# A change to a kernel

A Trainium2 kernel in raw Bass. Each change is traced through the code before it is run; then its result is given, and at the end why.

## The inputs

From the reference program:

~~~python
kernel_name = 'mk_lm_tower_d1_tok_ids512_r4_4382d6'
~~~

The reference program's inputs, by name, type and shape:

~~~text
x: int32 [2, 1024]
L0_tok_emb_weight: float32 [125, 128]
L0_tok_conv_weight: float32 [128, 1, 2]
L0_attn_w_qkv: float32 [1536, 128]
L0_attn_u_qkv: float32 [128]
L0_attn_sigma_qkv: float32 []
L0_attn_w_out: float32 [128, 512]
L0_attn_b_out: float32 [128]
L0_attn_u_out: float32 [512]
L0_attn_sigma_out: float32 []
L0_attn_temperature: float32 []
L0_ffn_controller: float32 [128, 16, 4]
L0_ffn_f1: float32 [128, 16, 4, 32]
L0_ffn_f2: float32 [16, 4, 32, 128]
~~~

## The kernel

This version passes the check below. Parts that the changes do not touch are left out, as marked.

~~~python
import numpy as np
from contextlib import ExitStack
import concourse.bass as bass
from concourse import mybir
F32 = mybir.dt.float32
F32R = mybir.dt.float32r
BF16 = mybir.dt.bfloat16
I32 = mybir.dt.int32
# ... lines 9 to 15 stand in the diff
H, DH = 8, 64
NT = SEQ // P
TILES = B * NT
# ... lines 19 to 22 left out
CW = 2 * P
HALF = SEQ // 2
GROUP = 16
ES = 64
F = 32
PAIRS = B * SEQ // (2 * GROUP)
GROUPS = 2 * PAIRS
PPT = PAIRS // TILES
NK = ES * F // P
QMAX = 127.0
ROUND = 12582912.0
NEG = -3.0e38
# ... lines 35 to 41 stand in the diff
            return ctx.enter_context(nc.sbuf_tensor(name, shape, dt))
        def sem(name):
# ... lines 44 to 49 stand in the diff
        ones = sb("ones", [P, P])
# ... lines 51 to 54 left out
        emb_sb = sb("emb_sb", [P, D])
        conv_sb = sb("conv_sb", [P, 2, D])
        quant = sb("quant", [P, 3 * D])
        table = sb("table", [P, 2, D])
        qs = sb("qs", [P, 8])
        wv_sb = sb("wv_sb", [P, H * DH])
        wo_sb = sb("wo_sb", [P, H // 2, D])
# ... lines 62 to 67 stand in the diff
        x2 = sb("x2", [P, TILES, D])
        x2t = sb("x2t", [P, B * SEQ])
        xt = sb("xt", [P, SEQ])
# ... lines 71 to 73 left out
        q_st = sb("q_st", [P, 2, SEQ], F32R)
        k_hi = sb("k_hi", [P, 2, SEQ], F32R)
        k_lo = sb("k_lo", [P, 2, SEQ], F32R)
        v_all = sb("v_all", [P, NT, H, P], F32R)
        v_slot = sb("v_slot", [P, 2, NT, P], F32R)
# ... lines 79 to 84 left out
        arena = sb("arena", [P, 8 * SEQ])
# ... lines 86 to 90 left out
        one_hot = [probs_flat[:, 2 * SEQ * b:2 * SEQ * b + SEQ + 1] for b in range(B)]
        x2_flat = x2[:, :, :].rearrange("p t d -> p (t d)")
        tok_sb = [x2_flat[:, SEQ * b:SEQ * (b + 1)].bitcast(I32) for b in range(B)]
# ... lines 94 to 104 stand in the diff
        o_pair = arena[:, 6 * SEQ:8 * SEQ].rearrange("p (s n) -> p s n", s=2)
        inter_p = arena[:, :].rearrange("p (j d) -> p j d", d=D)
        v_flat = v_all[:, :, :, :].rearrange("p t h c -> p (t h c)").bitcast(F32)
# ... lines 108 to 114 left out
        logits = arena[:, 0:SEQ]
        wait_passed = sem("wait_passed")
# ... lines 117 to 124 stand in the diff
        setup_pe = sem("setup_pe")
        setup_act = sem("setup_act")
        setup_pool = sem("setup_pool")
        one_hot_ready = sem("one_hot_ready")
        h_mm = sem("h_mm")
        h_ready = sem("h_ready")
# ... lines 131 to 137 left out
        xt_done = sem("xt_done")
# ... lines 139 to 144 stand in the diff
        work_mm = sem("work_mm")
        work_hi = sem("work_hi")
        work_read = sem("work_read")
# ... lines 148 to 183 left out
        N_CONST = 14
        def wait_apart(engine, semaphore, value):
            engine.wait_ge(semaphore, value)
            engine.sem_inc(wait_passed, 1)
# ... lines 188 to 194 stand in the diff
        LAST = {**SUM, (1, 3): "t0", (1, 5): "t1", (1, 7): "l0"}
        PAIR_WORK = [FIRST, MID, MID, SWITCH, AGAIN, MID, MID, LAST, {}]
# ... lines 197 to 207 stand in the diff
        def transposes_bank(t, a, drain):
            return 2 * (t - 1) + a if drain and t > 0 else TRANS + a
        def int_bank(c, q):
            return 4 * ((c + 1) % 2) + q
        def int_parts(c, q):
            experts = inter_t.rearrange("p j (u e) -> p e j u", u=2)
            return (experts[:, 16 * c + q:16 * c + 16:4, :, :],
# ... lines 215 to 221 stand in the diff
                self.index = p + i
                self.step0 = 2 * SPH * p + 2 * SPH * i
                self.chunk0 = 2 * CPH * p + 2 * CPH * i
                self.head_pair = p + i % 4
# ... lines 226 to 232 stand in the diff
                return self.use(*next(x for x in self.work if self.work[x] == kind))
            def high(self, k, t):
# ... lines 235 to 245 left out
        def _(pool):
# ... lines 247 to 267 left out
            pool.wait_ge(const_ready, count[0])
            const(pool.affine_select(out=quad[:, :], in_=quad[:, :], compare_op=ALU.is_ge, fill=0.0,
# ... lines 270 to 282 stand in the diff
                pool.tensor_tensor(rstd[:, tiles], rstd[:, tiles], powers[:, 0:tiles.stop - tiles.start], ALU.pow
# ... lines 284 to 286 left out
            pool.wait_ge(setup_dve, SETUP_RATIO)
            pool.tensor_tensor(norm_sb[:, 26:28], norm_sb[:, 24:26], powers[:, 2 * NT:2 * NT + 2],
                               ALU.pow).then_inc(setup_pool, 1)
            def add_bias(b):
# ... lines 291 to 298 stand in the diff
                pool.wait_ge(x2_done, 4 * j + 4)
                pool.tensor_copy(quarter(x2_hi, j), x2[:, 4 * j:4 * j + 4, :]).then_inc(x2_hi_done, 1)
# ... lines 301 to 317 left out
            def divide(pair):
                for k in range(2):
                    for t in range(SPH):
# ... lines 321 to 328 left out
                        if k == 1 and t < 2 and pair.i > 0:
# ... lines 330 to 332 left out
                            half = slice(t * HALF, (t + 1) * HALF)
                            pool.tensor_tensor(o_pair[:, 0, half], o_pair[:, 0, half], o_pair[:, 1, half],
                                               ALU.add).then_inc(o_summed, 1)
                        if (k, t) == (1, 4) and pair.i == 7:
                            pool.wait_ge(scores_ready, B * SPB - SPH)
# ... lines 338 to 343 stand in the diff
            pool.wait_ge(work_mm, Pair(7).use_of("l0"))
# ... lines 345 to 354 left out
        def _(sp):
            sp.dma_start(emb_sb[0:VOCAB, :], emb).then_inc(tables_loaded, 16)
# ... lines 357 to 363 stand in the diff
                             ).then_inc(w_loaded, 16)
            def head_part(k, which):
                rows = slice(DH * k, DH * (k + 1))
                for part in range(2):
                    half = slice(DH * part, DH * (part + 1))
                    for dst, w, low in ((q_st, 0, part), (k_hi, 1, 0), (k_lo, 1, 1)):
                        if w == which:
                            sp.dma_start(dst[half, k, :].bitcast(F32), pair_qk[rows, w, low, :]
                                         ).then_inc(qk_loaded[k], 16)
            def head_qk(k):
                head_part(k, 0)
                head_part(k, 1)
# ... lines 376 to 398 stand in the diff
                    sp.dma_start(o_pair[side, part, :], o_slot[DH * part:DH * (part + 1), k, :]
                                 ).then_inc(o_moved[k], 16)
# ... lines 401 to 415 stand in the diff
                    wait_apart(sp, work_mm, pair.use_of("k1"))
                    weights(pair.head_pair + 2)
                    wait_apart(sp, qk_split, 4 * pair.index + 4)
                    wait_apart(sp, scores_ready, pair.step0 + SPH)
# ... lines 420 to 433 left out
        def _(pe):
            def embed(c):
                b, bank = c // 2, c if c < 2 else WORK
                for t in range(4 * (c % 2), 4 * (c % 2) + 4):
                    dst = ps[:, bank, (t % 4) * P:(t % 4 + 1) * P]
                    pe.matmul(dst, one_hot[b][:, t * P:(t + 1) * P], table[:, 0, :], start=True, stop=False)
# ... lines 440 to 460 stand in the diff
                if t % 4 == 3:
# ... lines 462 to 492 stand in the diff
                own = t // 4
                for c in (1 - own, own):
                    bank = ps[:, SCORES + 2 * (t % 2) + c, :]
                    q = q_st[:, k, t * P:(t + 1) * P]
                    half = slice(c * HALF, (c + 1) * HALF)
# ... lines 498 to 502 left out
            def transposes(n, t, a, bank, begins):
# ... lines 504 to 508 left out
                for q in range(4):
                    col = (4 * a + q) * P
# ... lines 511 to 522 stand in the diff
                        ins = pe.matmul(ps[:, PV_BANK, 0:CW], v_slot[:, slot, jt, :], src[:, c_local % 2, jt, :],
                                        start=jt == 0 and src is pt_hi, stop=jt == NT - 1 and src is pt_lo)
                if quarter == 3:
                    ins.then_inc(pv_done, 1)
            def lagging(pair, k, t, drain=False):
                n = pair.step0 + k * SPH + t
                fresh = pair.i == 0 and k == 0
                tr = not (fresh and t < T_LAG) and not (drain and t >= T_LAG)
                late = t - PV_LAG - (t % 2 == 0)
                pv = not (fresh and late < 0) and not (drain and late >= 0)
# ... lines 533 to 550 stand in the diff
                    ins = pe.matmul(ps[u * ES:(u + 1) * ES, bank, :], ctrl_sb[:, :],
                                    x2_pairs[:, b * PAIRS // 2:(b + 1) * PAIRS // 2, u, :], start=True, stop=True)
                return ins
            def project_output(src, weights, c, bank):
                for j in range(4):
                    tile = 4 * c + j
                    ins = pe.matmul(ps[:, bank, j * P:(j + 1) * P], src[:, tile * P:(tile + 1) * P], weights,
                                    start=True, stop=True)
                return ins
            def work(pair, k, t):
# ... lines 561 to 578 stand in the diff
                    if kind[0] == "x":
                        pe.wait_ge(xhat_done, 2 * NT)
# ... lines 581 to 677 left out
            for i in range(TILES):
# ... lines 679 to 683 left out
                for j in range(PPT):
                    ins = pe.matmul(ps[32 * j:32 * (j + 1), i % 4, 0:D], perm[:, PPT * i + j, :],
                                    inter_p[:, PPT * i + j, :], start=True, stop=True, tile_position=(0, 32 * j))
# ... lines 687 to 718 stand in the diff
                if which == 0:
                    return act.activation(dst, ps[:, WORK, :], ACT.Copy, scale=q_scale)
                return act.activation(dst, ps[:, WORK, :], ACT.Copy)
# ... lines 722 to 744 stand in the diff
                    high_values(int(kind[1]), WORK).then_inc(work_hi, 1)
                elif kind[0] == "e":
                    tiles = slice(4 * int(kind[1]), 4 * int(kind[1]) + 4)
                    act.activation(h_sb[:, tiles, :], ps[:, WORK, :].rearrange("p (t d) -> p t d", d=D),
                                   ACT.Relu).then_inc(h_ready, 1)
# ... lines 750 to 781 left out
            def exponentials(pair, k, t):
                n = pair.step0 + k * SPH + t
                act.wait_ge(max_done, n + 1)
                if not (pair.i == 0 and k == 0 and t < 4):
                    act.wait_ge(pt_ready, 2 * n - 6)
                act.activation(probs[:, t % 4, :].rearrange("p (a c) -> p a c", a=2),
                               ps[:, SCORES + 2 * (t % 2):SCORES + 2 * (t % 2) + 2, :], ACT.Exp,
                               bias=neg_max[:, t % 4:t % 4 + 1],
                               accum_out=row_sum[:, t % 4:t % 4 + 1]).then_inc(exp_done, 1)
            def pair_steps(pair):
# ... lines 792 to 800 stand in the diff
                    act.wait_ge(taken_mm, i + 1)
                    act.activation(taken[:, :, 8 * i:8 * i + 8].rearrange("p e g -> p g e"),
                                   ps[:, TAKEN + i % 4, :].rearrange("p (g e) -> p g e", e=ES),
                                   ACT.Copy).then_inc(taken_done, 1)
# ... lines 805 to 811 stand in the diff
                               ).then_inc(x2t_done, 1)
# ... lines 813 to 828 left out
        def _(dve):
            count = [0]
            def link(ins):
                count[0] += 1
                ins.then_inc(setup_dve, 1)
                dve.wait_ge(setup_dve, count[0])
            link(dve.memset(qs[:, :], 0.0))
# ... lines 836 to 857 stand in the diff
                dve.memset(one_hot[b][:, 0:1], 0.0).then_inc(one_hot_ready, 1)
# ... lines 859 to 870 stand in the diff
                first, end = NORMS[g]
                for t in range(first, end):
                    dve.wait_ge(stat_done, TILES_BEFORE[g] + t - first + 1)
                    ins = dve.bn_aggr(mv[:, t, :], stats[:, t, :])
                ins.then_inc(setup_norm, 1)
                dve.wait_ge(setup_norm, g + 1)
                dve.tensor_scalar(rstd[:, first:end], mv[:, first:end, 1], EPS, None, ALU.add).then_inc(aggr_done, 1)
            def normalise_tile(t, dst, done):
                dve.tensor_scalar(dst, h_sb[:, t, :], mv[:, t, 0:1], rstd[:, t:t + 1],
                                  ALU.subtract, ALU.mult).then_inc(done, 1)
            for g in range(2):
                dve.wait_ge(h_ready, g + 1)
# ... lines 883 to 930 stand in the diff
            def break_ties(b, bank):
                return dve.tensor_tensor(of_batch(logit, b), ps[:, bank, :].rearrange("p (j t) -> p j t", t=GROUP),
                                         tie[:, :].unsqueeze(1).broadcast_to([P, PAIRS // 2, GROUP]), ALU.add)
            def largest(b):
                dve.tensor_reduce(of_batch(group_max, b), of_batch(logit, b), AXX, ALU.max).then_inc(choose, 1)
# ... lines 936 to 973 left out
            def work(pair, k, t):
# ... lines 975 to 977 left out
                if kind[0] == "s":
                    dve.wait_ge(work_mm, pair.use(k, t))
# ... lines 980 to 990 stand in the diff
                fresh = pair.i == 0 and k == 0
                if (fresh and t < T_LAG) or (drain and t >= T_LAG):
# ... lines 993 to 1005 left out
            def maxima(pair, k, t):
                n = pair.step0 + k * SPH + t
                dve.wait_ge(scores_ready, n + 1)
                dve.tensor_reduce(neg_max[:, t % 4:t % 4 + 1],
                                  ps[:, SCORES + 2 * (t % 2):SCORES + 2 * (t % 2) + 2, :].rearrange(
                                      "p a c -> p (a c)"), AXX, ALU.max, negate=True).then_inc(max_done, 1)
            def pair_steps(pair):
                for k in range(2):
                    for t in range(SPH):
                        maxima(pair, k, t)
# ... lines 1016 to 1021 stand in the diff
                        if pair.i == 0:
# ... lines 1023 to 1066 left out
                    dve.tensor_copy(*int_parts(c, q)).then_inc(int_right, 1)
# ... lines 1068 to 1076 stand in the diff
    import concourse.bacc as bacc
    from concourse.bass_utils import run_bass_kernel_spmd
    a = {k: np.asarray(v) for k, v in inputs.items()}
# ... lines 1080 to 1098 stand in the diff
        "b_out": a["L0_attn_b_out"].reshape(1, D),
        "controller": a["L0_ffn_controller"].reshape(D, ES),
# ... lines 1101 to 1113 left out
~~~

## The check

Each version is built for the chip and then run in the instruction-level simulator with its race detector on. The run must end, and the outputs must be finite and agree with the reference within bounds. A version can fail by a data race, a semaphore race, a deadlock, NaN or inf, wrong values, a read of memory that it has not written, or a refusal by the build. The simulator fills memory that was never written with NaN and refuses most reads of bytes that still belong to an earlier tile. The race detector takes semaphore waits and drains, with what follows from them, as order. Queue order serves between TensorE's matmuls and transposes, except in the row-tile case below; on another engine it does not order a compute instruction's write after an earlier compute instruction's read, whatever the distance. It also counts as data races, when nothing orders them, two engines on one PSUM bank and 32-partition quadrant, reads included; two matmuls from different row tiles of one tiling mode into one bank and quadrant; and two Pool instructions in which different Q7 cores both read or both write the same 16 partitions, the cores being counted from each operand's start partition. A wait on an engine's compute instruction covers its earlier compute instructions. Most reads of SBUF or PSUM bytes last written under another tensor's name are refused, padding included.

## Change 1, to the kernel above

~~~diff
--- before.py
+++ after.py
@@ -9,7 +9,6 @@
 ALU = mybir.AluOpType
 ACT = mybir.ActivationFunctionType
 AXX = mybir.AxisListType.X
-MAX_OVER_PARTITIONS = bass.bass_isa.ReduceOp.max
 P = 128
 B, SEQ, D = 2, 1024, 128
 VOCAB = 125
@@ -35,7 +34,7 @@
 EPS = 1e-5
 TIE = 1e-6 / (GROUP - 1)
 T_LAG, PV_LAG = 3, 5
-def layer_kernel(nc, tok, emb, conv, w_pairs, wv, wqkv_rows, u_qkv, wo_pairs, wo_twice, wo_rows, u_out,
+def layer_kernel(nc, tok, emb, conv, w_pairs, w_twice, wv, wqkv_rows, u_cols, wo_pairs, wo_twice, wo_rows,
                  sigma_qkv, sigma_out, temperature, b_out, controller, f1, f2, out):
     with ExitStack() as ctx:
         def sb(name, shape, dt=F32):
@@ -44,6 +43,7 @@
             return ctx.enter_context(nc.semaphore(name))
         ps = ctx.enter_context(nc.psum_tensor("ps", [P, 8, 512], F32))
         SCORES, TRANS, PV_BANK, WORK = 0, 4, 6, 7
+        top, v_ps, u2_ps, square_ps = ps[:, 2, 0:VOCAB], ps[:, 3, 0:13], ps[:, WORK, 0:5], ps[:, 3, 0:4]
         ident = sb("ident", [P, P])
         ident_b = sb("ident_b", [P, P], BF16)
         neg_diag = sb("neg_diag", [P, P], BF16)
@@ -62,6 +62,7 @@
         wo_last = sb("wo_last", [P, 2, D])
         sig = sb("sig", [P, 3])
         norm_sb = sb("norm_sb", [P, 32])
+        u_sb = sb("u_sb", [P, 1 + H // 2])
         w_slot = sb("w_slot", [P, 2, P])
         b_sb = sb("b_sb", [P, D])
         h_sb = sb("h_sb", [P, TILES, D])
@@ -94,11 +95,10 @@
         hidden = probs_flat[:, 0:2 * SEQ].rearrange("p (k g) -> p k g", g=GROUPS)
         result = probs_flat[:, 2 * SEQ:4 * SEQ].rearrange("p (t d) -> p t d", d=D)
         perm = x2t[:, :].rearrange("p (j t) -> p j t", t=2 * GROUP)
-        wu_sb = arena[:, 0:12 * P].rearrange("p (t d) -> p t d", d=D)
+        wt_sb = arena[:, 0:8 * P].rearrange("p (i w c) -> p i w c", w=2, c=P)
         wr_sb = arena[:, 12 * P:24 * P].rearrange("p (t d) -> p t d", d=D)
         wor_sb = arena[:, 24 * P:24 * P + H * DH]
-        wou_sb = arena[:, 28 * P:28 * P + H * DH]
-        uo_row, u_row = xt[:, 0:H * DH], xt[:, H * DH:H * DH + D]
+        twice_sb = arena[:, 28 * P:32 * P].rearrange("p (w k c) -> p w k c", w=2, k=2)
         x_hat = [arena[:, 4 * SEQ:5 * SEQ].rearrange("p (t d) -> p t d", d=D), x2[:, NT:TILES, :]]
         pair_qk = arena[:, 0:4 * SEQ].rearrange("p (w l n) -> p w l n", w=2, l=2)
         o_slot = arena[:, 4 * SEQ:6 * SEQ].rearrange("p (s n) -> p s n", s=2)
@@ -117,8 +117,11 @@
         const_ready = sem("const_ready")
         tok_loaded = [sem(f"tok_loaded{b}") for b in range(B)]
         tables_loaded = sem("tables_loaded")
-        wqkv_loaded = sem("wqkv_loaded")
-        wout_loaded = sem("wout_loaded")
+        wt_loaded = sem("wt_loaded")
+        proj_loaded = sem("proj_loaded")
+        twice_loaded = sem("twice_loaded")
+        rows_loaded = sem("rows_loaded")
+        sig_loaded = sem("sig_loaded")
         attn_loaded = sem("attn_loaded")
         ffn_loaded = sem("ffn_loaded")
         setup_dve = sem("setup_dve")
@@ -139,6 +142,9 @@
         v_mm = sem("v_mm")
         v_hi_done = sem("v_hi_done")
         v_lo_done = sem("v_lo_done")
+        first_mm = sem("first_mm")
+        first_hi = sem("first_hi")
+        first_lo = sem("first_lo")
         w_loaded = sem("w_loaded")
         qk_loaded = [sem(f"qk_loaded{i}") for i in range(2)]
         vs_loaded = [sem(f"vs_loaded{i}") for i in range(2)]
@@ -188,7 +194,8 @@
         SUM = {(1, 2): "s0", (1, 4): "s1"}
         QK = {(0, 3): "q0", (0, 5): "q1", (0, 7): "k0", (1, 1): "k1"}
         MID = {**QK, **SUM}
-        FIRST = {(0, 0): "e2", (0, 1): "e3", **QK}
+        FIRST = {(0, 0): "e2", (0, 1): "e3", (0, 4): "dk0", (0, 5): "dk1", (0, 6): "dq0", (0, 7): "dq1",
+                 (1, 1): "q0", (1, 2): "q1", (1, 3): "k0", (1, 4): "k1"}
         SWITCH = {(0, 0): "x0", (0, 1): "x1", (0, 2): "q0", (0, 3): "q1", (0, 5): "k0", (0, 7): "k1",
                   (1, 0): "v0", (1, 1): "v1", (1, 3): "v2", (1, 5): "v3", (1, 6): "v4", (1, 7): "v5", **SUM}
         AGAIN = {(0, 0): "v6", (0, 1): "v7", **MID}
@@ -197,11 +204,11 @@
         def order(work):
             return sorted(work)
         def highs(work):
-            return [x for x in order(work) if work[x][0] == "v"]
+            return [x for x in order(work) if work[x][0] in "dv"]
         def splits(work):
             return [x for x in order(work) if work[x][0] in "qk"]
-        USES = [4 + sum(len(w) for w in PAIR_WORK[:i]) for i in range(9)]
-        HIGHS = [4 + sum(len(highs(w)) for w in PAIR_WORK[:i]) for i in range(9)]
+        USES = [sum(len(w) for w in PAIR_WORK[:i]) for i in range(9)]
+        HIGHS = [sum(len(highs(w)) for w in PAIR_WORK[:i]) for i in range(9)]
         NORMS = [(0, 4), (4, 8), (8, 16), (0, 8), (8, 12), (12, 16)]
         TILES_BEFORE = [sum(b - a for a, b in NORMS[:g]) for g in range(len(NORMS))]
         LAST_OUTPUTS = [(0, 0, WORK), (0, 1, TRANS), (1, 0, TRANS + 1), (1, 1, WORK)]
@@ -215,7 +222,8 @@
                     ps[:, int_bank(c, q), :].rearrange("p (k j u) -> p k j u", k=4, u=2))
         CHOICES = (0, 1, PV_BANK, WORK)
         TAKEN = 2
-        SETUP_QK = {"k0": WORK, "k1": 0, "q0": 1, "q1": 2}
+        FIRST_HEAD = {"dk0": WORK, "dk1": TRANS, "dq0": 2, "dq1": TRANS + 1}
+        FIRST_VALUES = [PV_BANK, TRANS, TRANS + 1, PV_BANK, TRANS, TRANS + 1, PV_BANK, WORK]
         class Pair:
             def __init__(self, i, p=0):
                 self.work, self.b, self.i = PAIR_WORK[i], i // 4, i
@@ -226,7 +234,7 @@
                 self.head = 2 * p + 2 * (i % 4)
                 self.uses = len(MID) * p + USES[i]
                 self.highs = HIGHS[i]
-                self.slot_loads = 16 * p + 16 * (i + 1)
+                self.slot_loads = 16 * p + 16 * i
             def use(self, k, t):
                 return self.uses + order(self.work).index((k, t)) + 1
             def use_of(self, kind):
@@ -270,13 +278,6 @@
                                      base=31, pattern=[[32, 4]], channel_multiplier=-1))
             const(pool.tensor_scalar(tie[:, :], tie[:, :], TIE, 1.0, ALU.mult, ALU.mult))
             assert count[0] == N_CONST
-            pool.wait_ge(setup_dve, 3)
-            pool.partition_all_reduce(qs[:, 1:2], qs[:, 0:1], P, MAX_OVER_PARTITIONS).then_inc(setup_pool, 1)
-            pool.wait_ge(wqkv_loaded, 32)
-            pool.tensor_tensor(wu_sb, wr_sb, u_row.unsqueeze(1).broadcast_to([P, 12, D]), ALU.mult
-                               ).then_inc(setup_pool, 1)
-            pool.wait_ge(wout_loaded, 16 * 5)
-            pool.tensor_tensor(wou_sb, wor_sb, uo_row, ALU.mult).then_inc(setup_pool, 1)
             def deviations(g):
                 tiles = slice(*NORMS[g])
                 pool.wait_ge(aggr_done, g + 1)
@@ -291,8 +292,6 @@
                 pool.wait_ge(xhat_done, NT * (b + 1))
                 pool.tensor_tensor(h_sb[:, b * NT:(b + 1) * NT, :], h_sb[:, b * NT:(b + 1) * NT, :],
                                    b_sb[:, :].unsqueeze(1).broadcast_to([P, NT, D]), ALU.add).then_inc(bias_added, 1)
-            pool.wait_ge(attn_loaded, 64)
-            add_bias(0)
             def quarter(parts, j):
                 return parts[j // 2][:, 4 * (j % 2):4 * (j % 2) + 4, :]
             def token_high(j):
@@ -338,6 +337,9 @@
                             token_high(0)
                         if (k, t) == (1, 5) and pair.i == 7:
                             token_high(1)
+                        if (k, t) == (1, 5) and pair.i == 0:
+                            pool.wait_ge(attn_loaded, 32)
+                            add_bias(0)
                         if (k, t) == (1, 7) and pair.i == 0:
                             add_bias(1)
             run_pairs(pool, divide)
@@ -357,7 +359,7 @@
             sp.dma_start(conv_sb[0:VOCAB, :, :].rearrange("p k d -> p (k d)"),
                          conv.rearrange("(o k) d -> o (k d)", o=1).partition_broadcast(VOCAB)
                          ).then_inc(tables_loaded, 16)
-            for b in range(B):
+            def tokens(b):
                 sp.dma_start(tok_sb[b], tok[b:b + 1, :].partition_broadcast(P)).then_inc(tok_loaded[b], 16)
             def weights(index):
                 sp.dma_start(w_slot[:, :, :].rearrange("p w c -> p (w c)"), w_pairs[index, :, :]
@@ -376,23 +378,20 @@
             def head_v(h, k):
                 sp.dma_start(v_slot[:, k, :, :].bitcast(F32), v_all[:, :, h, :].bitcast(F32)
                              ).then_inc(vs_loaded[k], 16)
-            sp.dma_start(uo_row, u_out.partition_broadcast(P)).then_inc(wout_loaded, 16)
-            sp.dma_start(wor_sb, wo_rows).then_inc(wout_loaded, 16)
-            weights(0)
-            sp.dma_start(wv_sb[:, :], wv).then_inc(attn_loaded, 16)
+            tokens(0)
+            sp.dma_start(u_sb[:, :], u_cols).then_inc(wt_loaded, 16)
+            sp.dma_start(wt_sb.rearrange("p i w c -> p i (w c)"), w_pairs[0:H // 2].rearrange("i d c -> d i c")
+                         ).then_inc(wt_loaded, 16)
+            sp.dma_start(wv_sb[:, :], wv).then_inc(proj_loaded, 16)
+            sp.dma_start(wo_sb[:, :, :], wo_pairs).then_inc(proj_loaded, 16)
+            sp.dma_start(twice_sb.rearrange("p w k c -> p (w k c)"), w_twice).then_inc(twice_loaded, 16)
+            tokens(1)
+            weights(1)
             sp.dma_start(b_sb[:, :], b_out.partition_broadcast(P)).then_inc(attn_loaded, 16)
-            sp.dma_start(wo_sb[:, :, :], wo_pairs).then_inc(attn_loaded, 16)
             sp.dma_start(wo_last[:, :, :], wo_twice).then_inc(attn_loaded, 16)
             sp.dma_start(ctrl_sb[:, :], controller).then_inc(ffn_loaded, 16)
             sp.dma_start(f1_sb[:, :], f1).then_inc(ffn_loaded, 16)
             sp.dma_start(f2_sb[:, :, :], f2).then_inc(ffn_loaded, 16)
-            sp.wait_ge(work_read, 2)
-            head_part(0, 1)
-            sp.wait_ge(work_read, 4)
-            head_part(0, 0)
-            weights(1)
-            sp.wait_ge(v_lo_done, NT)
-            head_v(0, 0)
             def move_output(k):
                 side = slice(DH * k, DH * (k + 1))
                 for part in range(2):
@@ -401,15 +400,14 @@
             def pair_loads(pair):
                 if pair.i > 0:
                     wait_apart(sp, scores_ready, pair.step0)
-                head_qk(1)
+                    head_qk(1)
                 if pair.i == 4:
                     wait_apart(sp, work_read, pair.use_of("v7"))
                     wait_apart(sp, pv_done, pair.chunk0 - CPH)
                     head_v(0, 0)
                 if pair.i > 0:
                     wait_apart(sp, pv_done, pair.chunk0)
-                head_v(pair.head + 1, 1)
-                if pair.i > 0:
+                    head_v(pair.head + 1, 1)
                     wait_apart(sp, o_done, pair.chunk0)
                     move_output(1)
                 if pair.i < 7:
@@ -440,21 +438,31 @@
                     ins = pe.matmul(dst, one_hot[b][:, 1 + t * P:1 + (t + 1) * P], table[:, 1, :],
                                     start=False, stop=True)
                 return ins
+            pe.wait_ge(const_ready, N_CONST)
+            pe.wait_ge(setup_dve, SETUP_DIAG)
+            pe.matmul(top, ones[0:VOCAB, :], quant[0:VOCAB, 0:VOCAB], start=True, stop=True).then_inc(setup_pe, 1)
+            pe.wait_ge(wt_loaded, 32)
+            for t in range(12):
+                if t == 8:
+                    pe.wait_ge(proj_loaded, 32)
+                rows = wt_sb[:, t % 4, t // 4, :] if t < 8 else wv_sb[:, (t - 8) * P:(t - 7) * P]
+                pe.matmul(v_ps[:, t:t + 1], rows, u_sb[:, 0:1], start=True, stop=True)
+            for j in range(H // 2):
+                last = pe.matmul(v_ps[:, 12:13], wo_sb[:, j, :], u_sb[:, 1 + j:2 + j], start=j == 0,
+                                 stop=j == H // 2 - 1)
+            last.then_inc(setup_pe, 1)
             pe.wait_ge(setup_dve, SETUP_TABLES)
             pe.wait_ge(one_hot_ready, 2)
             embed(0).then_inc(h_mm, 1)
             embed(1).then_inc(h_mm, 1)
-            pe.wait_ge(setup_dve, SETUP_VECTORS)
+            pe.wait_ge(rows_loaded, 32)
+            pe.wait_ge(setup_act, 2)
             for t in range(12):
-                last = pe.matmul(ps[:, 6, 0:1], wr_sb[:, t, :], norm_sb[:, t:t + 1],
-                                 start=t == 0, stop=t == 11)
-            last.then_inc(setup_pe, 1)
+                pe.matmul(u2_ps[:, 0:1], wr_sb[:, t, :], norm_sb[:, t:t + 1], start=t == 0, stop=t == 11)
             for t in range(4):
-                last = pe.matmul(ps[:, 7, t:t + 1], wor_sb[:, t * P:(t + 1) * P], norm_sb[:, 12:13],
+                last = pe.matmul(u2_ps[:, 1 + t:2 + t], wor_sb[:, t * P:(t + 1) * P], norm_sb[:, 12:13],
                                  start=True, stop=True)
             last.then_inc(setup_pe, 1)
-            pe.wait_ge(setup_act, 3)
-            pe.wait_ge(const_ready, N_CONST)
             for t in range(NT):
                 pe.wait_ge(xhat_done, t + 1)
                 ins = pe.transpose(ps[:, 5 + t // 4, (t % 4) * P:(t % 4 + 1) * P], x_hat[0][:, t, :], ident[:, :])
@@ -462,31 +470,38 @@
                     ins.then_inc(xt_mm, 1)
             def project_values(t, bank):
                 return pe.matmul(ps[:, bank, :], xt[:, t * P:(t + 1) * P], wv_sb[:, :], start=True, stop=True)
-            def project_qk(kind, bank=WORK):
+            def project_qk(kind):
                 which, c = "qk".index(kind[0]), int(kind[1])
-                return pe.matmul(ps[:, bank, :], w_slot[:, which, :], xt[:, c * HALF:(c + 1) * HALF],
+                return pe.matmul(ps[:, WORK, :], w_slot[:, which, :], xt[:, c * HALF:(c + 1) * HALF],
                                  start=True, stop=True)
-            pe.wait_ge(h_ready, 2)
-            pe.wait_ge(w_loaded, 16)
-            for kind in SETUP_QK:
-                pe.wait_ge(xt_done, int(kind[1]) + 1)
-                project_qk(kind, SETUP_QK[kind]).then_inc(work_mm, 1)
-                if kind == "k0":
+            def project_twice(kind, k, bank):
+                which, c = "qk".index(kind[1]), int(kind[2])
+                return pe.matmul(ps[:, bank, :], twice_sb[:, which, k, :], xt[:, c * HALF:(c + 1) * HALF], start=True, stop=True)
+            pe.wait_ge(twice_loaded, 16)
+            for kind, bank in FIRST_HEAD.items():
+                pe.wait_ge(xt_done, int(kind[2]) + 1)
+                project_twice(kind, 0, bank).then_inc(first_mm, 1)
+                if kind == "dk0":
                     pe.wait_ge(setup_dve, SETUP_SQUARES)
-                    pe.matmul(ps[:, 4, 0:4], ones[:, :], norm_sb[:, 18:22], start=True, stop=True
+                    pe.matmul(square_ps, ones[:, :], norm_sb[:, 18:22], start=True, stop=True
                               ).then_inc(setup_pe, 1)
-            pe.wait_ge(attn_loaded, 64)
-            pe.wait_ge(setup_dve, SETUP_RATIO)
-            for t in range(NT):
-                if t == 3:
-                    pe.wait_ge(work_read, 1)
-                if t >= 4:
-                    pe.wait_ge(v_lo_done, t - 3)
-                project_values(t, 4 + t % 4).then_inc(v_mm, 1)
-            pe.wait_ge(work_read, 4)
+            def first_values(t):
+                for i in (2 * t, 2 * t + 1):
+                    if i == 2:
+                        pe.wait_ge(first_lo, 4)
+                    if i >= 3:
+                        pe.wait_ge(v_lo_done, 2 * min(i - 2, 4))
+                    if i == 7:
+                        pe.wait_ge(work_read, 2)
+                    project_values(i, FIRST_VALUES[i]).then_inc(v_mm, 1)
             def scores(pair, k, t):
                 n = pair.step0 + k * SPH + t
-                if t == 0:
+                if pair.i == 0:
+                    if k == 0 and t == 0:
+                        pe.wait_ge(first_lo, 3)
+                    if k == 1 and t in (0, 4):
+                        pe.wait_ge(work_read, pair.use_of("dq1" if t else "dq0"))
+                elif t == 0:
                     pe.wait_ge(qk_loaded[k], 6 * pair.slot_loads)
                 if not (pair.i == 0 and k == 0 and t < 2):
                     pe.wait_ge(exp_done, n - 1)
@@ -511,12 +526,14 @@
                     ins = pe.transpose(ps[:, bank, q * P:(q + 1) * P],
                                        probs[:, (t - T_LAG) % 4, col:col + P], ident[:, :])
                 ins.then_inc(pt_ready, 1)
-            def values(chunk, c_local, slot, slot_loads, quarter, begins):
+            def values(chunk, c_local, slot, slot_loads, quarter, begins, direct):
                 if quarter == 0:
                     pe.wait_ge(lo_done, 4 * chunk + 4)
                     if not begins:
                         pe.wait_ge(o_done, chunk)
-                    if c_local == 0:
+                    if begins:
+                        pe.wait_ge(v_lo_done, 2 * NT)
+                    if c_local == 0 and not direct:
                         pe.wait_ge(vs_loaded[slot], slot_loads)
                 for jt in (2 * quarter, 2 * quarter + 1):
                     for src in (pt_hi, pt_lo):
@@ -533,18 +550,19 @@
                 c_local = late // 2 % CPH
                 chunk = pair.chunk0 + k * CPH + late // 2
                 slot = k if late >= 0 else 1 - k
-                loads = pair.slot_loads - (16 if k == 0 and late < 0 else 0)
                 if fresh and t == T_LAG:
-                    pe.wait_ge(v_lo_done, NT)
+                    pe.wait_ge(v_lo_done, 12)
                 for half in range(2):
                     if tr:
                         transposes(n, t, half, transposes_bank(t, half, drain),
                                    (fresh and t == T_LAG) or (drain and t > 0))
+                if fresh and t < 4:
+                    first_values(t)
                 work(pair, k, t)
                 for half in range(2):
                     if pv:
-                        values(chunk, c_local, slot, loads, half + (2 if t % 2 == 0 else 0),
-                               fresh and t == PV_LAG)
+                        values(chunk, c_local, slot, pair.slot_loads, half + (2 if t % 2 == 0 else 0),
+                               fresh and t == PV_LAG, pair.i == 0 and (k, late) >= (0, 0))
             def expert_logits(b, bank):
                 x2_pairs = x2t[:, :].rearrange("p (j u t) -> p j u t", u=2, t=GROUP)
                 for u in range(2):
@@ -561,18 +579,20 @@
                 kind = pair.work.get((k, t))
                 if not kind:
                     return
-                pe.wait_ge(work_read, pair.use(k, t) - 1)
+                if kind != "e2":
+                    pe.wait_ge(work_read, pair.use(k, t) - 1)
                 if kind == "q0":
-                    pe.wait_ge(w_loaded, 16 * (pair.index + 2))
+                    pe.wait_ge(w_loaded, 16 * (pair.index + 1))
                 if kind in ("q0", "q1") and pair.i == 3:
                     pe.wait_ge(xt_done, 2 + int(kind[1]) + 1)
                 if kind[0] in "qk":
                     ins = project_qk(kind)
+                elif kind[0] == "d":
+                    ins = project_twice(kind, 1, WORK)
                 elif kind[0] == "v":
                     ins = project_values(int(kind[1]), WORK)
                 elif kind[0] == "e":
                     pe.wait_ge(one_hot_ready, 2 * B)
-                    pe.wait_ge(v_lo_done, NT)
                     ins = embed(int(kind[1]))
                 elif kind[0] in "xt":
                     c = int(kind[1])
@@ -687,32 +707,32 @@
                 ins.then_inc(res_mm, 1)
         @block.scalar
         def _(act):
-            act.dma_start(u_row, u_qkv.partition_broadcast(P)).then_inc(wqkv_loaded, 16)
-            act.dma_start(wr_sb, wqkv_rows).then_inc(wqkv_loaded, 16)
             for i, x in enumerate((sigma_qkv, sigma_out, temperature)):
-                act.dma_start(sig[:, i:i + 1], x.partition_broadcast(P)).then_inc(wout_loaded, 16)
+                act.dma_start(sig[:, i:i + 1], x.partition_broadcast(P)).then_inc(sig_loaded, 16)
+            act.wait_ge(tok_loaded[0], 16)
+            act.dma_start(wr_sb, wqkv_rows).then_inc(rows_loaded, 16)
+            act.dma_start(wor_sb, wo_rows).then_inc(rows_loaded, 16)
             def embedded(c):
                 act.wait_ge(h_mm, c + 1)
                 act.activation(h_sb[:, 4 * c:4 * c + 4, :], ps[:, c, :].rearrange("p (t d) -> p t d", d=D),
                                ACT.Relu).then_inc(h_ready, 1)
-            act.wait_ge(wout_loaded, 16 * 5)
+            act.wait_ge(sig_loaded, 48)
             act.activation(norm_sb[:, 28:29], sig[:, 2:3], ACT.Exp).then_inc(setup_act, 1)
+            act.wait_ge(setup_pe, 2)
+            act.activation(norm_sb[:, 0:13], v_ps, ACT.Copy).then_inc(setup_act, 1)
             embedded(0)
             embedded(1)
-            act.wait_ge(setup_pe, 1)
-            act.activation(norm_sb[:, 13:14], ps[:, 6, 0:1], ACT.Copy).then_inc(setup_act, 1)
-            act.wait_ge(setup_pe, 2)
-            act.activation(norm_sb[:, 14:18], ps[:, 7, 0:4], ACT.Copy).then_inc(setup_act, 1)
+            act.wait_ge(setup_pe, 3)
+            act.activation(norm_sb[:, 13:18], u2_ps, ACT.Copy).then_inc(setup_act, 1)
             for c in range(2):
                 act.wait_ge(xt_mm, c + 1)
                 act.activation(xt[:, c * HALF:(c + 1) * HALF], ps[:, 5 + c, :], ACT.Copy).then_inc(xt_done, 1)
             q_scale, v_scale = norm_sb[:, 31:32], norm_sb[:, 29:30]
-            def high_qk(kind, bank):
-                which, c = "qk".index(kind[0]), int(kind[1])
-                dst = pair_qk[:, which, 0, c * HALF:(c + 1) * HALF].bitcast(F32R)
-                if which == 0:
-                    return act.activation(dst, ps[:, bank, :], ACT.Copy, scale=q_scale)
-                return act.activation(dst, ps[:, bank, :], ACT.Copy)
+            def high_twice(kind, k, bank):
+                half = slice(int(kind[2]) * HALF, (int(kind[2]) + 1) * HALF)
+                if kind[1] == "q":
+                    return act.activation(q_st[:, k, half], ps[:, bank, :], ACT.Copy, scale=q_scale)
+                return act.activation(k_hi[:, k, half], ps[:, bank, :], ACT.Copy)
             def whole_qk(kind):
                 which, c = "qk".index(kind[0]), int(kind[1])
                 dst = pair_qk[:, which, 1, c * HALF:(c + 1) * HALF]
@@ -722,23 +742,30 @@
             def high_values(t, bank):
                 return act.activation(v_all[:, t, :, 0:DH], ps[:, bank, :].rearrange("p (h c) -> p h c", c=DH),
                                       ACT.Copy, scale=v_scale)
-            for j, kind in enumerate(SETUP_QK):
-                act.wait_ge(work_mm, j + 1)
-                if kind == "q0":
+            for j, (kind, bank) in enumerate(FIRST_HEAD.items()):
+                act.wait_ge(first_mm, j + 1)
+                if kind == "dq0":
                     act.wait_ge(setup_dve, SETUP_SCALES)
-                high_qk(kind, SETUP_QK[kind]).then_inc(work_hi, 1)
-            for t in range(NT):
-                act.wait_ge(v_mm, t + 1)
-                high_values(t, 4 + t % 4).then_inc(v_hi_done, 1)
+                high_twice(kind, 0, bank).then_inc(first_hi, 1)
+            def first_values(t):
+                for i in (2 * t, 2 * t + 1):
+                    act.wait_ge(v_mm, i + 1)
+                    bank = ps[:, FIRST_VALUES[i], :].rearrange("p (h c) -> p h c", c=DH)
+                    act.activation(v_slot[:, 0:2, i, 0:DH], bank[:, 0:2, :], ACT.Copy, scale=v_scale
+                                   ).then_inc(v_hi_done, 1)
+                    act.activation(v_all[:, i, 2:H, 0:DH], bank[:, 2:H, :], ACT.Copy, scale=v_scale
+                                   ).then_inc(v_hi_done, 1)
             def work(pair, k, t):
                 kind = pair.work.get((k, t))
                 if not kind or kind[0] in "sl":
                     return
                 act.wait_ge(work_mm, pair.use(k, t))
                 if kind[0] in "qk":
-                    if kind == "q0":
+                    if kind == "q0" and pair.i > 0:
                         act.wait_ge(qk_loaded[1], 6 * pair.slot_loads)
                     whole_qk(kind).then_inc(work_read, 1)
+                elif kind[0] == "d":
+                    high_twice(kind, 1, WORK).then_inc(work_hi, 1)
                 elif kind[0] == "v":
                     if kind == "v0":
                         act.wait_ge(vs_loaded[1], pair.slot_loads)
@@ -792,9 +819,14 @@
                 for k in range(2):
                     for t in range(SPH):
                         lagging(pair, k, t)
+                        first = pair.i == 0 and k == 0 and t < 4
+                        if first:
+                            first_values(t)
+                            exponentials(pair, k, t)
                         work(pair, k, t)
                         output(pair, k, t)
-                        exponentials(pair, k, t)
+                        if not first:
+                            exponentials(pair, k, t)
             run_pairs(act, pair_steps)
             def take(tiles):
                 for i in tiles:
@@ -805,7 +837,7 @@
             for t in range(PV_LAG):
                 lagging(Pair(8), 0, t, drain=True)
                 output(Pair(8), 0, t, drain=True)
-            act.wait_ge(vs_loaded[1], 16 * 8)
+            act.wait_ge(vs_loaded[1], 16 * 7)
             for c in range(2):
                 act.wait_ge(x2t_mm, c + 1)
                 act.activation(x2t[:, (2 + c) * HALF:(3 + c) * HALF], ps[:, TRANS + c, :], ACT.Copy
@@ -836,22 +868,21 @@
             link(dve.memset(table[:, :, :], 0.0))
             dve.wait_ge(tables_loaded, 32)
             link(dve.tensor_reduce(qs[0:VOCAB, 0:1], emb_sb[0:VOCAB, :], AXX, ALU.max, apply_absolute_value=True))
-            link(dve.tensor_reduce(qs[0:VOCAB, 2:3], conv_sb[0:VOCAB, :, :].rearrange("p k d -> p (k d)"), AXX,
-                                   ALU.max, apply_absolute_value=True))
-            dve.wait_ge(setup_pool, 1)
-            link(dve.tensor_scalar(qs[0:VOCAB, 3:5], qs[0:VOCAB, 1:3], 1.0 / QMAX, None, ALU.mult))
-            link(dve.reciprocal(qs[0:VOCAB, 5:7], qs[0:VOCAB, 3:5]))
-            parts = [(emb_sb[0:VOCAB, :], quant[0:VOCAB, 0:D], 0),
-                     (conv_sb[0:VOCAB, :, :].rearrange("p k d -> p (k d)"), quant[0:VOCAB, D:3 * D], 1)]
-            for w, q, i in parts:
+            dve.wait_ge(const_ready, N_CONST)
+            link(dve.tensor_scalar(quant[0:VOCAB, 0:VOCAB], ident[0:VOCAB, 0:VOCAB], qs[0:VOCAB, 0:1], None, ALU.mult))
+            assert count[0] == SETUP_DIAG
+            def scale(i):
+                link(dve.tensor_scalar(qs[0:VOCAB, 3 + i:4 + i], qs[0:VOCAB, 1 + i:2 + i], 1.0 / QMAX, None, ALU.mult))
+                link(dve.reciprocal(qs[0:VOCAB, 5 + i:6 + i], qs[0:VOCAB, 3 + i:4 + i]))
+            def quantise(w, q, i):
                 link(dve.tensor_scalar(q, w, qs[0:VOCAB, 5 + i:6 + i], ROUND, ALU.mult, ALU.add))
                 link(dve.tensor_scalar(q, q, ROUND, qs[0:VOCAB, 3 + i:4 + i], ALU.subtract, ALU.mult))
                 link(dve.tensor_tensor(q, q, w, ALU.subtract))
                 link(dve.tensor_tensor(q, w, q, ALU.add))
-            for k in range(2):
-                link(dve.tensor_tensor(table[0:VOCAB, k, :], quant[0:VOCAB, 0:D],
-                                       quant[0:VOCAB, D * (k + 1):D * (k + 2)], ALU.mult))
-            assert count[0] == SETUP_TABLES
+            conv_flat = conv_sb[0:VOCAB, :, :].rearrange("p k d -> p (k d)")
+            link(dve.tensor_reduce(qs[0:VOCAB, 2:3], conv_flat, AXX, ALU.max, apply_absolute_value=True))
+            scale(1)
+            quantise(conv_flat, quant[0:VOCAB, D:3 * D], 1)
             def rows_of(b):
                 dve.wait_ge(tok_loaded[b], 16)
                 dve.wait_ge(const_ready, N_CONST)
@@ -859,12 +890,14 @@
                 dve.tensor_scalar(one_hot[b][:, 1:SEQ + 1], tok_sb[b], float(VOCAB - 1), vocab_id[:, :],
                                   ALU.min, ALU.is_equal).then_inc(one_hot_ready, 1)
             rows_of(0)
-            dve.wait_ge(setup_pool, 2)
-            link(dve.tensor_reduce(norm_sb[:, 0:12], wu_sb, AXX, ALU.add))
-            dve.wait_ge(setup_pool, 3)
-            link(dve.tensor_reduce(norm_sb[:, 12:13], wou_sb, AXX, ALU.add))
-            assert count[0] == SETUP_VECTORS
-            rows_of(1)
+            dve.wait_ge(setup_pe, 1)
+            link(dve.tensor_reduce(qs[0:VOCAB, 1:2], top[0:VOCAB, :], AXX, ALU.max))
+            scale(0)
+            quantise(emb_sb[0:VOCAB, :], quant[0:VOCAB, 0:D], 0)
+            for k in range(2):
+                link(dve.tensor_tensor(table[0:VOCAB, k, :], quant[0:VOCAB, 0:D],
+                                       quant[0:VOCAB, D * (k + 1):D * (k + 2)], ALU.mult))
+            assert count[0] == SETUP_TABLES
             def tile_statistics(t):
                 dve.bn_stats(stats[:, t, :], h_sb[:, t, :]).then_inc(stat_done, 1)
             def variances(g):
@@ -883,48 +916,61 @@
                 for t in range(*NORMS[g]):
                     tile_statistics(t)
                 variances(g)
+            sq = norm_sb[:, 22:24]
+            scratch = quant[:, 0:12]
+            def squares(a, n, col):
+                v = norm_sb[:, a:a + n]
+                link(dve.tensor_tensor(scratch[:, 0:n], v, v, ALU.mult))
+                link(dve.tensor_reduce(norm_sb[:, col:col + 1], scratch[:, 0:n], AXX, ALU.add))
+            dve.wait_ge(setup_act, 2)
+            squares(0, 12, 18)
+            squares(12, 1, 19)
             for g in range(2):
                 dve.wait_ge(rstd_done, g + 1)
                 for t in range(*NORMS[g]):
                     normalise_tile(t, x_hat[0][:, t, :], xhat_done)
             dve.wait_ge(setup_act, 3)
-            sq = norm_sb[:, 22:24]
-            scratch = quant[:, 0:12]
-            for a, n, col in ((0, 12, 18), (12, 1, 19), (13, 1, 20), (14, 4, 21)):
-                v = norm_sb[:, a:a + n]
-                link(dve.tensor_tensor(scratch[:, 0:n], v, v, ALU.mult))
-                link(dve.tensor_reduce(norm_sb[:, col:col + 1], scratch[:, 0:n], AXX, ALU.add))
+            squares(13, 1, 20)
+            squares(14, 4, 21)
             assert count[0] == SETUP_SQUARES
-            dve.wait_ge(setup_pe, 3)
-            link(dve.reciprocal(sq, ps[:, 4, 2:4]))
-            link(dve.tensor_tensor(norm_sb[:, 24:26], ps[:, 4, 0:2], sq, ALU.mult))
+            dve.wait_ge(setup_pe, 4)
+            link(dve.reciprocal(sq, square_ps[:, 2:4]))
+            link(dve.tensor_tensor(norm_sb[:, 24:26], square_ps[:, 0:2], sq, ALU.mult))
             assert count[0] == SETUP_RATIO
-            dve.wait_ge(setup_pool, 4)
-            dve.wait_ge(wout_loaded, 16 * 5)
-            dve.wait_ge(setup_act, 3)
+            dve.wait_ge(setup_pool, 1)
+            dve.wait_ge(sig_loaded, 48)
             link(dve.tensor_tensor(norm_sb[:, 29:31], norm_sb[:, 26:28], sig[:, 0:2], ALU.mult))
             link(dve.scalar_tensor_tensor(norm_sb[:, 31:32], norm_sb[:, 29:30], norm_sb[:, 28:29],
                                           norm_sb[:, 29:30], ALU.mult, ALU.mult))
             assert count[0] == SETUP_SCALES
             q_scale, v_scale, o_scale = norm_sb[:, 31:32], norm_sb[:, 29:30], norm_sb[:, 30:31]
             dve.wait_ge(const_ready, N_CONST)
-            def low_qk(kind, bank):
-                which, c = "qk".index(kind[0]), int(kind[1])
-                high = pair_qk[:, which, 0, c * HALF:(c + 1) * HALF]
-                dst = pair_qk[:, which, 1, c * HALF:(c + 1) * HALF].bitcast(F32R)
-                if which == 0:
-                    return dve.scalar_tensor_tensor(dst, ps[:, bank, :], q_scale, high, ALU.mult, ALU.subtract)
-                return dve.tensor_tensor(dst, ps[:, bank, :], high, ALU.subtract)
+            def low_twice(kind, k, bank):
+                half = slice(int(kind[2]) * HALF, (int(kind[2]) + 1) * HALF)
+                if kind[1] == "q":
+                    low = q_st[DH:P, k, half]
+                    return dve.scalar_tensor_tensor(low, ps[DH:P, bank, :], q_scale[DH:P, :], low.bitcast(F32),
+                                                    ALU.mult, ALU.subtract)
+                return dve.tensor_tensor(k_lo[:, k, half], ps[:, bank, :], k_hi[:, k, half].bitcast(F32), ALU.subtract)
             def low_values(t, bank):
                 return dve.scalar_tensor_tensor(
                     v_all[:, t, :, DH:P], ps[:, bank, :].rearrange("p (h c) -> p h c", c=DH), v_scale,
                     v_all[:, t, :, 0:DH].bitcast(F32), ALU.mult, ALU.subtract)
-            for j, kind in enumerate(SETUP_QK):
-                dve.wait_ge(work_hi, j + 1)
-                low_qk(kind, SETUP_QK[kind]).then_inc(work_read, 1)
-            for t in range(NT):
-                dve.wait_ge(v_hi_done, t + 1)
-                low_values(t, 4 + t % 4).then_inc(v_lo_done, 1)
+            for j, (kind, bank) in enumerate(FIRST_HEAD.items()):
+                dve.wait_ge(first_hi, j + 1)
+                low_twice(kind, 0, bank).then_inc(first_lo, 1)
+            rows_of(1)
+            def first_values(t):
+                for i in (2 * t, 2 * t + 1):
+                    bank = ps[:, FIRST_VALUES[i], :].rearrange("p (h c) -> p h c", c=DH)
+                    dve.wait_ge(v_hi_done, 2 * i + 1)
+                    dve.scalar_tensor_tensor(v_slot[:, 0:2, i, DH:P], bank[:, 0:2, :], v_scale,
+                                             v_slot[:, 0:2, i, 0:DH].bitcast(F32), ALU.mult, ALU.subtract
+                                             ).then_inc(v_lo_done, 1)
+                    dve.wait_ge(v_hi_done, 2 * i + 2)
+                    dve.scalar_tensor_tensor(v_all[:, i, 2:H, DH:P], bank[:, 2:H, :], v_scale,
+                                             v_all[:, i, 2:H, 0:DH].bitcast(F32), ALU.mult, ALU.subtract
+                                             ).then_inc(v_lo_done, 1)
             def of_batch(a, b):
                 return a[:, b * PAIRS // 2:(b + 1) * PAIRS // 2]
             logit = logits.rearrange("p (j t) -> p j t", t=GROUP)
@@ -980,11 +1026,14 @@
                     add_output((pair.i - 1) // 4 * NT + 4 * int(kind[1]), WORK)
                     return
                 if kind == "l0":
-                    dve.wait_ge(qk_loaded[1], 6 * 16 * 8)
+                    dve.wait_ge(qk_loaded[1], 6 * 16 * 7)
                     dve.wait_ge(work_mm, pair.use(k, t))
                     break_ties(0, WORK).then_inc(work_read, 1)
                     return
                 dve.wait_ge(work_hi, pair.high(k, t))
+                if kind[0] == "d":
+                    low_twice(kind, 1, WORK).then_inc(work_read, 1)
+                    return
                 low_values(int(kind[1]), WORK).then_inc(work_read, 1)
             def lagging(pair, k, t, drain=False):
                 n = pair.step0 + k * SPH + t
@@ -1016,6 +1065,8 @@
                         if not (pair.i == 0 and k == 0 and t == 0):
                             reciprocals(pair, k, t)
                         lagging(pair, k, t)
+                        if pair.i == 0 and k == 0 and t < 4:
+                            first_values(t)
                         work(pair, k, t)
                         if (k, t) == (1, 7) and pair.i in (0, 4):
                             dve.wait_ge(bias_added, 1 + pair.i // 4)
@@ -1068,9 +1119,9 @@
             for i in range(TILES):
                 dve.wait_ge(res_mm, i + 1)
                 dve.tensor_tensor(result[:, i, :], ps[:, i % 4, 0:D], h_sb[:, i, :], ALU.add).then_inc(result_done, 1)
-SETUP_TABLES = 16
-SETUP_VECTORS = SETUP_TABLES + 2
-SETUP_SQUARES = SETUP_VECTORS + 8
+SETUP_DIAG = 4
+SETUP_TABLES = 20
+SETUP_SQUARES = SETUP_TABLES + 8
 SETUP_RATIO = SETUP_SQUARES + 2
 SETUP_SCALES = SETUP_RATIO + 2
 def kernel(**inputs):
@@ -1080,19 +1131,20 @@
     w = a["L0_attn_w_qkv"]
     wo = a["L0_attn_w_out"]
     pairs = w[:2 * H * DH].reshape(2, H // 2, P, D).transpose(1, 3, 0, 2).reshape(H // 2, D, 2 * P)
+    first = w[:2 * H * DH].reshape(2, H, DH, D)[:, :2]
     wo_t = wo.reshape(D, H, DH).transpose(2, 1, 0)
     arrays = {
         "tok": a["x"].astype(np.int32, copy=False),
         "emb": a["L0_tok_emb_weight"],
         "conv": a["L0_tok_conv_weight"].reshape(D, 2).T,
         "w_pairs": np.concatenate([pairs, pairs[:2]], axis=0),
+        "w_twice": np.stack([first, first], axis=2).transpose(4, 0, 1, 2, 3).reshape(D, 4 * P),
         "wv": w[2 * H * DH:].T,
         "wqkv_rows": w.reshape(12, P, D).transpose(1, 0, 2),
-        "u_qkv": a["L0_attn_u_qkv"].reshape(1, D),
+        "u_cols": np.concatenate([a["L0_attn_u_qkv"].reshape(1, D), a["L0_attn_u_out"].reshape(H // 2, P)]).T,
         "wo_pairs": wo_t.reshape(DH, H // 2, 2, D).transpose(2, 0, 1, 3).reshape(P, H // 2, D),
         "wo_twice": np.concatenate([wo_t[:, H - 2:], wo_t[:, H - 2:]], axis=0),
         "wo_rows": wo,
-        "u_out": a["L0_attn_u_out"].reshape(1, H * DH),
         "sigma_qkv": a["L0_attn_sigma_qkv"].reshape(1, 1),
         "sigma_out": a["L0_attn_sigma_out"].reshape(1, 1),
         "temperature": a["L0_attn_temperature"].reshape(1, 1),
~~~

### Trace

1. Diff in order.
   - The Pool all-reduce constant goes. Arguments `w_twice` and `u_cols` arrive; `u_qkv` and `u_out` leave.
   - PSUM views: `top` (bank 2), `v_ps` and `square_ps` (bank 3), `u2_ps` (bank 7). New SBUF `u_sb` [128,5].
   - Arena views `wt_sb` 0:1024 and `twice_sb` 3584:4096; new load semaphores and `first_mm/hi/lo`.
   - `FIRST` gains dk0, dk1, dq0, dq1; `USES` and `HIGHS` start at 0; `FIRST_HEAD` and `FIRST_VALUES` name banks; `slot_loads` drops by 16.
   - Pool loses three setup operations; `add_bias(0)` moves. SP loads are reordered, and pair 0 loses its `head_qk(1)` and `head_v` loads.
   - PE gets matrix-vector setup, `project_twice`, `first_values`, new waits in `scores` and `values`, and changed ones in `work`.
   - ACT and DVE get matching copies; setup counts and host arrays change.

2. Setup counts. DVE links: qs, table, emb reduce, diagonal = 4 = `SETUP_DIAG`. Conv reduce 5, scale 7, quantise 11, top reduce 12, scale 14, quantise 18, two tables 20 = `SETUP_TABLES`. Four `squares` calls add 8, then 2, then 2. All constants agree.

3. Does `top` give the maximum? ones.T @ diag puts qs[c] in column c of every row, and the reduce over 125 columns takes the largest. Quant columns 0:125 are rewritten only after `dve.wait_ge(setup_pe, 1)`. Closed.

4. Host layouts. `wt_sb[:, t % 4, t // 4, :]` is pair i=t%4, which=t//4, and `pairs` is (i, D, w, p), so column t holds rows 128t..128t+127. `wo_sb` row p of j is input 128j+p, matching `u_out` reshaped (4,128). `w_twice` becomes D,(w,k,dup,dh), 512 columns. Each equals what its view expects.

5. Are the arena views overwritten early? `whole_qk` writes 1024:2048 and 3072:4096 from step (1,1) on. `twice_sb` is last read by dq1 at (0,7); k1 overwrites it at (1,4), after that product was consumed. `wr_sb` and `wor_sb` are read before `setup_pe` 3. Closed.

6. Setup banks. Bank 2 `top` is read before `SETUP_TABLES`, which PE awaits before later using bank 2 for dq0. Bank 3 `v_ps` is copied before `setup_act` 2, which PE awaits before `square_ps`. Bank 7 `u2_ps` is copied (`setup_act` 3) by ACT before its xt copies, so `xt_done` covers it for dk0. Scores at t=0 wait `first_lo` 3, which covers DVE's reads of banks 7, 4 and 2.

7. Semaphore counts. Sorted `FIRST` gives uses e2=1, e3=2, dk0=3, dk1=4, dq0=5, dq1=6, q0=7 to k1=10. Scores of k=1 wait 5 at t=0 and 6 at t=4. `w_loaded`: pair 0 waits 16 for `weights(1)`, pair 1 waits 32. `slot_loads` = 16i equals i loads for both k. All reachable.

8. Are one-hot bytes overwritten before embed? `one_hot[1]` is in probs slots 2 and 3. ACT's `work` at t=1 waits for e3's matmul before `exponentials` at t=2. Closed.

9. `first_values` banks [6,4,5,6,4,5,6,7]. i=0 bank 6: xt copy done by `xt_done` 2. i=1 bank 4: dk1 read by `first_lo` 3. i=2 bank 5: `first_lo` 4. i=3 waits `v_lo_done` 2, i=4 waits 4, i=5 waits 6, i=6 waits 8: each covers the earlier tile in its bank. i=7 goes to bank 7 after `work_read` 2, so e3 has been read. Step 3's transposes wait `v_lo_done` 12, which frees banks 4 and 5.

10. Who next writes bank 7 after i=7? PE issues i=7 in step (0,3). ACT reads bank 7 in two activations (`v_hi_done` 15, 16), and DVE reads it in two operations (`v_lo_done` 15, 16). In step (0,4), `work` has kind dk0: `pe.wait_ge(work_read, pair.use(k, t) - 1)`, value 2, then `project_twice(kind, 1, WORK)` writes all of bank 7. `work_read` 2 was met before i=7 was even issued, because i=7 itself waits for it. Nothing in `work` names `v_lo_done`.

11. Does another PE wait between i=7 and dk0 cover the reads? Full coverage comes with `pe.wait_ge(v_lo_done, 2 * NT)`, value 16, but that is in `values` under `begins`, at t == PV_LAG = 5. At t=4, late = 4-5-1 = -2, so pv is false and `values` does not run. `first_values` is skipped, as t<4 fails.

12. Scores at n=4 wait `exp_done` 3, that is exponentials 0 to 2, all issued on ACT before `first_values(3)`. Were scores run one step ahead, `exp_done` 4 would cover ACT's reads, since ACT runs `first_values(3)` before exponentials(3). That needs only maxima(3), which DVE issues before its `first_values(3)`, so DVE's reads stay uncovered. Two steps ahead is excluded: scores (1,0) would wait for dq0 ahead of the lagging (0,6) that issues it.

13. The transposes at step 4 have five lines left out. What they consume is probs of step 1 and the transposed banks as drained by step 3's `lagging`. DVE runs `lagging` before `first_values(3)`, and so does ACT. A drain wait of that kind orders PE only behind work issued earlier than the bank 7 reads.

14. So the dk0 matmul and DVE's last two reads of bank 7 (i=7, heads 0:2 and 2:8) have no order; ACT's reads have none either if scores run in step. The Trainium skill's PSUM page says a TensorE write and a VectorE or ScalarE access in one bank and quadrant collide, and that the hardware does not arbitrate. This also replaces V tile 7 before its low part is formed.

15. Remaining places, briefly. dk1 to dq1 each wait for the preceding `work_read`, which the d branch increments after DVE's read. `values` waits for all 16 before bank 6 is reused. In `low_twice`, the q operands all start at partition 64. No operand refusal or cycle appears.

16. Weighing: the bank 7 reuse from value tile 7 to dk0 is unordered on every schedule by the printed lines; only the hidden transpose waits could alter it, and their evident purpose falls short. The forecast is a data race on PSUM bank 7 in pair 0, step (0,4).

Verdict before the run: it fails with a data race (chance of passing: 12 in 100).

### Result

The version failed with a data race.

~~~text
PsumBankConflict: PSUM bank conflict (core 0): DVE READ(ps) and the earlier Activation READ(ps) both use PSUM bank 6, partitions 0-31, and nothing orders them: the earlier instruction is Activation instruction #18 and engine DVE is only synchronized with Activation instructions through #17.
Prior Instruction I-4664 : ACT Activation out=[dt.float32r@v_all_set+256:[[8192, 128], [128, 6], [1, 64]]] in=[dt.float32@ps_set+3200:[[4096, 128], [1, 384]], 0, dt.float32@norm_sb_set+29:[[32, 128], [1, 1]], 0] func=ActivationFunctionType.Copy  update:S[v_hi_done]++1
Current Instruction I-6303 : DVE TensorScalarPtr wait:S[v_hi_done]>=1 out=[dt.float32r@v_slot_set+64:[[2048, 128], [1024, 2], [1, 64]]] in=[dt.float32@ps_set+3072:[[4096, 128], [1, 128]], dt.float32@norm_sb_set+29:[[32, 128], [1, 1]], dt.float32@v_slot_set:[[2048, 128], [1024, 2], [1, 64]]] op0=AluOpType.mult reverse0=False op1=AluOpType.subtract reverse1=False apply_transpose=False is_tensor_scalar_addr=False is_scalar_tensor_tensor=True is_tensor_tensor_scan=False negate_second_output=False  update:S[v_lo_done]++1
~~~

## Trying a fix

The message sets a DVE read of bank 6 against a read of bank 6 by Activation instruction #18; DVE is synchronized only through #17. In ACT's `first_values`, tile i=0 lies in bank 6 and is read twice: `bank[:, 0:2, :]` raises `v_hi_done` to 1, `bank[:, 2:H, :]` to 2. The added line `dve.wait_ge(v_hi_done, 2 * i + 1)` lets DVE read heads 0:2 after the first, beside the second. Every tile has this slip. Two readers of one bank and quadrant need an order, so DVE must wait for count 2i + 2 before either read; the later wait then becomes redundant. Separately, steps 10 to 14 found value tile 7's reads of bank 7 unordered with dk0's matmul; PE needs `v_lo_done` 16 there.

~~~diff
--- before.py
+++ after.py
@@ -589,4 +589,6 @@
                     ins = project_qk(kind)
                 elif kind[0] == "d":
+                    if kind == "dk0":
+                        pe.wait_ge(v_lo_done, 2 * NT)
                     ins = project_twice(kind, 1, WORK)
                 elif kind[0] == "v":
@@ -964,9 +966,8 @@
                 for i in (2 * t, 2 * t + 1):
                     bank = ps[:, FIRST_VALUES[i], :].rearrange("p (h c) -> p h c", c=DH)
-                    dve.wait_ge(v_hi_done, 2 * i + 1)
+                    dve.wait_ge(v_hi_done, 2 * i + 2)
                     dve.scalar_tensor_tensor(v_slot[:, 0:2, i, DH:P], bank[:, 0:2, :], v_scale,
                                              v_slot[:, 0:2, i, 0:DH].bitcast(F32), ALU.mult, ALU.subtract
                                              ).then_inc(v_lo_done, 1)
-                    dve.wait_ge(v_hi_done, 2 * i + 2)
                     dve.scalar_tensor_tensor(v_all[:, i, 2:H, DH:P], bank[:, 2:H, :], v_scale,
                                              v_all[:, i, 2:H, 0:DH].bitcast(F32), ALU.mult, ALU.subtract
~~~

DVE now starts on a value tile only after both ACT reads of its bank, and `v_lo_done` 16 holds dk0 until tile 7 has been read. No cycle appears: ACT and DVE run `first_values(3)` in step 3, and its last matmul is issued before dk0. Counts stay unchanged. The remaining risk is another fault among the many changed setup and load orders, hidden until now, partly behind left-out lines. Chance of passing: 69 in 100.

The patched version passed the check.

The pass confirms that waiting for both ACT reads of a tile removes the reported pair; the patched version was not run on a chip. The patch cures the fault. It gives up the overlap of DVE's heads 0:2 read with ACT's second activation on the same tile, which was itself the fault. The dk0 wait was not tested alone, so the run does not prove that it was needed. By the printed lines it orders tile 7's bank 7 reads before the overwrite.

## Why change 1 failed

The check counts reads by two engines on one PSUM bank and quadrant as a race, so DVE has to wait for ACT's last read of a tile, not for the read that made its own operand. Before the change one activation per value tile raised `v_hi_done` once, and DVE's wait for `t + 1` covered all of ACT's reads.

A run on a chip could go wrong too, wherever the two reads overlap: the Trainium skill's PSUM page gives ScalarE-read with VectorE-read in one bank and quadrant as raising `PSUM_COLLISION`, with colliding readers mostly getting wrong data.

The trace in hindsight. The forecast of a data race came true by another cause: steps 10 to 14 settled on dk0 overwriting bank 7, while the reported pair is DVE and ACT both reading bank 6 for tile 0. Step 9 listed the first values' banks but tested only reuse by PE, and step 10 counted two activations and two operations without comparing the `2 * i + 1` wait with them. Step 15's remaining places missed it as well.

The bank 7 gap was not reported by this run. The patched version adds `pe.wait_ge(v_lo_done, 2 * NT)` ahead of dk0 and so does not have it; since both mends went in together, the pass does not show whether the check would have reported the gap. Steps 10 and 11 hold on the printed lines; steps 12 and 13 leaned on left-out ones.

To carry over. When one engine's evacuation of a PSUM bank is split into two instructions, check that each access by another engine to that bank and quadrant is ordered against both of them, not only against the one whose result it uses, since two reads in one bank and quadrant also collide.
